# A change to a kernel

A Trainium2 kernel in raw Bass. Each change is traced through the code before it is run; then its result is given, and at the end why.

## The inputs

From the reference program:

~~~python
kernel_name = 'mk_xattn_seq_d2_seqx_r4_f3f353'
~~~

The reference program's inputs, by name, type and shape:

~~~text
x: float32 [8, 100, 512]
ctx_2048: float32 [8, 361, 512]
L0_xattn_w_q: float32 [512, 512]
L0_xattn_w_k: float32 [512, 512]
L0_xattn_w_v: float32 [512, 512]
L0_xattn_w_o: float32 [512, 512]
L0_xattn_alpha: float32 []
L1_xattn_ln1_scale: float32 [512]
L1_xattn_ln1_offset: float32 [512]
L1_xattn_wq1: float32 [512, 2048]
L1_xattn_bq1: float32 [2048]
L1_xattn_wk1: float32 [512, 2048]
L1_xattn_bk1: float32 [2048]
L1_xattn_wv1: float32 [512, 2048]
L1_xattn_bv1: float32 [2048]
L1_xattn_wo1: float32 [2048, 512]
L1_xattn_bo1: float32 [512]
L1_xattn_bias_k1: float32 [1, 1, 16, 128]
L1_xattn_bias_v1: float32 [1, 1, 16, 128]
L1_xattn_ln2_scale: float32 [512]
L1_xattn_ln2_offset: float32 [512]
L1_xattn_wq2: float32 [512, 2048]
L1_xattn_bq2: float32 [2048]
L1_xattn_wk2: float32 [512, 2048]
L1_xattn_bk2: float32 [2048]
L1_xattn_wv2: float32 [512, 2048]
L1_xattn_bv2: float32 [2048]
L1_xattn_wo2: float32 [2048, 512]
L1_xattn_bo2: float32 [512]
L1_xattn_bias_k2: float32 [1, 1, 16, 128]
L1_xattn_bias_v2: float32 [1, 1, 16, 128]
L1_xattn_ln_mlp_scale: float32 [512]
L1_xattn_ln_mlp_offset: float32 [512]
L1_xattn_w_fc1: float32 [512, 2048]
L1_xattn_b_fc1: float32 [2048]
L1_xattn_w_fc2: float32 [2048, 512]
L1_xattn_b_fc2: float32 [512]
~~~

## The kernel

This version passes the check below. Parts that the changes do not touch are left out, as marked.

~~~python
from contextlib import ExitStack
import numpy as np
import concourse.bass as bass
from concourse import mybir
F32 = mybir.dt.float32
F32R = mybir.dt.float32r
ACT = mybir.ActivationFunctionType
ALU = mybir.AluOpType
AX_X = mybir.AxisListType.X
P = 128
B, L, D = 8, 100, 512
S = 361
T = S + 1
H = 16
DC = D // P
HALVES = 2
TURNS = HALVES
NB = B // HALVES
N = NB * L
NQ = N // 2
# ... lines 21 to 23 left out
PAIRS = H // 2
STEPS = 2 * NB
# ... lines 26 to 31 left out
Y_BANKS = (5, 6, 3, 4, 5, 6, 7, 3)
WQ, WK, WV, WO = range(4)
SCALE_COL, OFFSET_COL, RES_COL = range(3)
def build(nc, xT_d, ctxT_d, ctx_d, l0w_d, alpha_d, pair_w_d, cols_d, rows_d, norm_d, mlp_w_d, mlp_b_d, out_d):
    with ExitStack() as ctx:
        def sb(name, shape, dt=F32, stack=ctx):
            return stack.enter_context(nc.sbuf_tensor(name, shape, dt))
        def split(name, shape, stack=ctx):
            return sb(name + "_hi", shape, F32R, stack), sb(name + "_lo", shape, F32R, stack)
        def sem(name):
            return ctx.enter_context(nc.semaphore(name))
        ident = sb("ident", [P, P])
        mean_w = sb("mean_w", [P, P])
        zero_col = sb("zero_col", [P, 1])
# ... lines 46 to 56 stand in the diff
        c_hi, c_lo = split("ctxT", [P, DC, NB * T])
        r_hi, r_lo = split("ctx_rows", [P, NB * 3, D])
        with ExitStack() as before_turns:
# ... lines 60 to 83 stand in the diff
            rstd = sb("rstd", [P, 2, NQ], F32, norm)
        with ExitStack() as mlp:
            gelu = sb("gelu", [P, 2, N], F32, mlp)
            g_hi, g_lo = split("g", [P, 2, N], mlp)
            x_next = sb("x_next", [P, DC, N], F32, mlp)
            w1_hi, w1_lo = split("w1", [P, 2, D], mlp)
            w2_hi, w2_lo = split("w2", [P, 2, D], mlp)
            y_out = sb("y_out", [P, DC, N], F32, mlp)
        u_hi, u_lo = split("u", [P, DC, 2, N])
# ... lines 93 to 104 stand in the diff
        def sems(names):
            return [sem(n) for n in names.split()]
        const_ready, const0, x_ready = sems("const_ready const0 x_ready")
        alpha_ld, cols_ld, mlp_b_ld, ct_ld, cr_clear = sems("alpha_ld cols_ld mlp_b_ld ct_ld cr_clear")
        x_ld = [sem(f"x_ld{j}") for j in range(2)]
        xn_ld = sem("xn_ld")
        cr_ld = sem("cr_ld")
        l0w_ld = [sem(f"l0w_ld{j}") for j in range(2 * DC)]
        x_hi_s, x_lo_s, ct_hi_s, ct_lo_s, cr_hi_s, cr_lo_s = sems("x_hi_s x_lo_s ct_hi_s ct_lo_s cr_hi_s cr_lo_s")
# ... lines 114 to 121 stand in the diff
        vb_ld, dv_s, dv_hi_s, dv_lo_s = sems("vb_ld dv_s dv_hi_s dv_lo_s")
        bq_ready, bk_ready, bv_ready, kcol_hi, kcol_lo = sems("bq_ready bk_ready bv_ready kcol_hi kcol_lo")
        q_mm, q_hi_s, q_lo_s, k_mm, k_hi_s, k_lo_s = sems("q_mm q_hi_s q_lo_s k_mm k_hi_s k_lo_s")
        s_mm, s_max, s_neg, s_exp, s_rcp, s_norm = sems("s_mm s_max s_neg s_exp s_rcp s_norm")
        pt_mm, pt_hi_s, pt_lo_s, pb_s, u_mm, u_hi_s, u_lo_s = sems("pt_mm pt_hi_s pt_lo_s pb_s u_mm u_hi_s u_lo_s")
        o_mm, o_hi_s, o_lo_s, y_mm, y_add = sems("o_mm o_hi_s o_lo_s y_mm y_add")
        mstage_ld = [sem(f"mstage_ld{j}") for j in range(4)]
        w1_hi_s, w2_hi_s, w1_ready, w2_ready, mlp_b_ready = sems("w1_hi_s w2_hi_s w1_ready w2_ready mlp_b_ready")
        g_mm, g_gelu, g_hi_s, g_lo_s, m_mm, m_add = sems("g_mm g_gelu g_hi_s g_lo_s m_mm m_add")
# ... lines 131 to 135 left out
        def chunk(ap, c):
            return ap[:, c * P:(c + 1) * P]
        def piece(n):
            return slice(n * NQ, (n + 1) * NQ)
        def added(half, l):
            return half * (LAYERS * PAIRS * 8) + l * (PAIRS * 8) + TURNS * DC
        def batch(b):
            return slice(b * L, (b + 1) * L)
# ... lines 144 to 244 left out
        def _(pool):
            def copy(out, in_):
                return nc.gpsimd.tensor_tensor(out, in_, zero_col[0:in_.shape[0], :].broadcast_to(tuple(in_.shape)), ALU.add)
# ... lines 248 to 255 left out
            def ctx_rows_lo(b, done):
                pool.wait_ge(cr_hi_s, done + 1)
                nc.gpsimd.tensor_tensor(r_lo[0:CH, 3 * b:3 * b + 3, :], cr_stage[0:CH, :, :],
                                        r_hi[0:CH, 3 * b:3 * b + 3, :].bitcast(F32), ALU.subtract).then_inc(cr_lo_s, 1)
            def split_one(hi, lo, slot, u, hi_s, done, pairs_before):
                copy(hi, stage[slot][:, u, :]).then_inc(hi_s, 1)
                pool.wait_ge(hi_s, pairs_before * 2 + (u + 1))
                nc.gpsimd.tensor_tensor(lo, stage[slot][:, u, :], hi.bitcast(F32), ALU.subtract).then_inc(done, 1)
# ... lines 264 to 272 left out
            with pool.Fori(0, HALVES) as half:
                with pool.Fori(0, LAYERS) as l:
# ... lines 275 to 287 left out
                    def split_wv(pair, first):
                        pool.wait_ge(stage_ld[0], (pg + pair) * 32 + 16)
                        for u in range(2):
                            wait(pool, o_mm, (pg + pair) * 2, u - 1, first)
                            split_one(wv_hi[:, u, :], wv_lo[:, u, :], 0, u, wv_hi_s, wv_done, pg + pair)
                    def split_wo(pair, u, first):
                        if u == 0:
# ... lines 295 to 313 stand in the diff
                        split_wk(pair + 1, False)
                        split_wv(pair, first)
                    split_pair(0, True, False)
                    split_pair(1, False, False)
                    with pool.Fori(2, PAIRS - 1) as pair:
# ... lines 319 to 325 stand in the diff
                    pool.wait_ge(w1_hi_s, fb + (k + 1))
                    nc.gpsimd.tensor_tensor(w1_lo[:, k % 2, :], mlp_stage[k % 4][:, 0, :],
                                            w1_hi[:, k % 2, :].bitcast(F32), ALU.subtract).then_inc(w1_ready, 1)
                def w2_low(fb, k):
                    pool.wait_ge(w2_hi_s, fb + (k + 1))
                    nc.gpsimd.tensor_tensor(w2_lo[:, k % 2, :], mlp_stage[k % 4][:, 1, :],
                                            w2_hi[:, k % 2, :].bitcast(F32), ALU.subtract).then_inc(w2_ready, 1)
# ... lines 333 to 348 left out
        def _(pe):
            def mm3(out, w_hi, w_lo, x_hi, x_lo, start=True, stop=True):
                pe.matmul(out, w_hi, x_hi, start=start, stop=False)
                pe.matmul(out, w_hi, x_lo, start=False, stop=False)
                return pe.matmul(out, w_lo, x_hi, start=False, stop=stop)
            def product(out, w_hi, w_lo, x_hi, x_lo):
                for c in range(DC):
                    mm = mm3(out, w_hi(c), w_lo(c), x_hi(c), x_lo(c), start=(c == 0), stop=(c == DC - 1))
                return mm
            def single_head():
                for j in range(2):
                    for c in range(DC):
                        pe.wait_ge(l0w_ld[j * DC + c], 32)
                        for g in range(DC):
                            mm = pe.matmul(bank[j * DC + g], chunk(l0w[2 * j][:, c, :], g), l0w[2 * j + 1][:, c, :],
                                           start=(c == 0), stop=(c == DC - 1))
                            if c == DC - 1:
                                mm.then_inc(lw_mm, 1)
                def scores0(turn, b):
                    pe.wait_ge(ct_lo_s, turn * NB + b + 1)
# ... lines 369 to 371 left out
                for turn in range(TURNS):
                    xs_hi, xs_lo = ((h_hi, h_lo), (x1_hi, x1_lo))[turn]
                    pe.wait_ge(x_lo_s, turn + 1)
                    if turn == 0:
                        pe.wait_ge(lw_lo, DC)
                    else:
                        pe.wait_ge(y_add, DC)
                    for m in range(DC):
                        product(bank[m][:, 0:N], lambda c: chunk(qk_hi[:, c, :], m), lambda c: chunk(qk_lo[:, c, :], m),
# ... lines 381 to 387 stand in the diff
                        pe.wait_ge(ls_norm, done + 1)
                        for t, (t0, rows) in enumerate(CHUNKS):
                            mm = pe.transpose(bank[6][0:rows, t * L:(t + 1) * L], prob0[0:L, t0:t0 + rows],
                                              ident[0:L, 0:L])
                        mm.then_inc(lp_mm, 1)
                        if b + 1 < NB:
# ... lines 394 to 398 left out
                        for m in range(DC):
                            for t, (_, rows) in enumerate(CHUNKS):
                                mm = mm3(bank[7][:, m * L:(m + 1) * L], chunk(r_hi[0:rows, 3 * b + t, :], m),
                                         chunk(r_lo[0:rows, 3 * b + t, :], m), p0_hi[0:rows, t, :], p0_lo[0:rows, t, :],
                                         start=(t == 0), stop=(t == 2))
                        mm.then_inc(lu_mm, 1)
                    pe.wait_ge(lu_lo, turn * NB + NB)
                    for m in range(DC):
                        product(bank[m][:, 0:N], lambda c: chunk(vo_hi[:, c, :], m), lambda c: chunk(vo_lo[:, c, :], m),
                                lambda c: h_hi[:, c, :], lambda c: h_lo[:, c, :]).then_inc(ld_mm, 1)
            def norm_sums(k2, between=None):
                for n in range(2):
                    for c in range(DC):
                        mm = pe.matmul(bank[5 + n][:, 0:NQ], mean_w[:, :], xT[:, c, piece(n)], start=(c == 0),
                                       stop=(c == DC - 1))
                    mm.then_inc(n_mean, 1)
                if between is not None:
                    between()
                for n in range(2):
                    pe.wait_ge(n_sq, k2 + n + 1)
                    for c in range(DC):
                        mm = pe.matmul(bank[3 + n][:, 0:NQ], mean_w[:, :], sq[:, n, c, :], start=(c == 0),
                                       stop=(c == DC - 1))
                    mm.then_inc(n_var, 1)
            def layer(half, l):
# ... lines 424 to 437 left out
                pe.wait_ge(n_lo, half * 6 + l * 2 + 2)
                pe.wait_ge(cr_lo_s, ctx_parts(half))
                def queries(pair2, u, r):
                    pe.wait_ge(wq_done, pair2 + (u + 1))
                    product(bank[R_BANK + r][:, 0:N], lambda c: chunk(wq_hi[:, u, :], c), lambda c: chunk(wq_lo[:, u, :], c),
                            lambda c: h_hi[:, c, :], lambda c: h_lo[:, c, :]).then_inc(q_mm, 1)
                def prob_rows(st, i, first):
                    pe.wait_ge(s_norm, st + (i + 1))
                    wait(pe, pt_lo_s, st, i, first)
                    for t, (t0, rows) in enumerate(CHUNKS):
                        mm = pe.transpose(bank[PT_BANK][0:rows, t * L:(t + 1) * L], prob[0:L, t0:t0 + rows],
                                          ident[0:L, 0:L])
                    mm.then_inc(pt_mm, 1)
                def attend(st, b, first, added_before=None):
                    pe.wait_ge(pt_lo_s, st + (2 * b + 2))
                    if added_before is not None:
                        pe.wait_ge(y_add, added_before)
                    for m in range(DC):
                        if m % 2 == 0:
                            wait(pe, u_lo_s, st, 2 * b - 1 + m // 2, first)
                        out = bank[U_BANK + m // 2][:, (m % 2) * 2 * L:(m % 2 + 1) * 2 * L]
                        for t, (_, rows) in enumerate(CHUNKS):
                            mm = mm3(out, chunk(r_hi[0:rows, 3 * b + t, :], m), chunk(r_lo[0:rows, 3 * b + t, :], m),
# ... lines 461 to 478 stand in the diff
                    for m in range(DC):
                        y = u * DC + m
                        if st is not None and y in (2, 3, 7):
                            pe.wait_ge(u_lo_s, st + {2: 1, 3: 2, 7: 3}[y])
# ... lines 483 to 489 stand in the diff
                    st = pg * STEPS
                    ya = added(half, l) + (pair - 1) * 8
                    for i in range(STEPS):
                        if not (first and i < 2):
                            keys(pair, i, first)
                        if i == 0:
                            if not first:
                                attend((pg - 1) * STEPS, 2, False, ya)
                            queries(pg * 2, 0, 1)
                        if i == 1:
                            queries(pg * 2, 1, 0)
# ... lines 501 to 507 stand in the diff
                            project(pg, ya, 0, st)
                        if i == 7 and not first:
                            project(pg, ya, 1, st)
# ... lines 511 to 516 left out
                def scores_at(pg, i, first):
# ... lines 518 to 523 left out
                    mm3(bank[S_BANK][0:L, 0:T], q_hi[:, u, batch(b)], q_lo[:, u, batch(b)],
                        k_hi[:, u, :], k_lo[:, u, :]).then_inc(s_mm, 1)
                ends_apart(pe, PAIRS, pair_steps)
                end = ph * PAIRS + (PAIRS - 1)
                ya = added(half, l) + (PAIRS - 1) * 8
# ... lines 529 to 537 stand in the diff
                pe.wait_ge(x_ready, x_is(half, LAYERS))
                norm_sums(half * 6 + 4)
                pe.wait_ge(n_lo, half * 6 + 6)
# ... lines 541 to 565 left out
        def _(act):
            def copy(out, in_):
                return nc.scalar.activation(out, in_, ACT.Copy)
            def split_ctx_hi(b, done):
                act.wait_ge(ct_ld, done * 16 + 16)
                copy(c_hi[:, :, b * T + 1:(b + 1) * T], ct_stage[:, :, :]).then_inc(ct_hi_s, 1)
                act.wait_ge(cr_ld, done * 48 + 48)
                copy(r_hi[0:CH, 3 * b:3 * b + 3, :], cr_stage[0:CH, :, :]).then_inc(cr_hi_s, 1)
            def single_head():
# ... lines 575 to 578 left out
                def weights_hi(j):
                    for g in range(j * DC, j * DC + DC):
                        act.wait_ge(lw_mm, g + 1)
                        copy((qk_hi, vo_hi)[j][:, g % DC, :], bank[g]).then_inc(lw_hi, 1)
                def queries_hi(turn):
                    for m in range(DC):
                        act.wait_ge(lq_mm, turn * DC + m + 1)
                        copy(q2_hi[:, m, :], bank[m][:, 0:N]).then_inc(lq_hi, 1)
                def exp0(turn, b):
                    act.wait_ge(ls_neg, turn * NB + b + 1)
# ... lines 589 to 591 left out
                def batches(turn, between):
                    exp0(turn, 0)
                    for b in range(NB):
                        act.wait_ge(lp_mm, turn * NB + b + 1)
                        copy(p0_hi[0:CH, :, :].rearrange("p t q -> p (t q)"), bank[6][0:CH, 0:3 * L]).then_inc(lp_hi, 1)
                        if b + 1 < NB:
                            exp0(turn, b + 1)
                        act.wait_ge(lu_mm, turn * NB + b + 1)
                        copy(h_hi[:, :, batch(b)], bank[7][:, 0:DC * L].rearrange("p (m q) -> p m q", q=L))\
                            .then_inc(lu_hi, 1)
                        between(b)
                act.wait_ge(x_ld[0], 16)
                copy(h_hi[:, :, :], xT[:, :, :]).then_inc(x_hi_s, 1)
                split_ctx_hi(0, 0)
                split_ctx_hi(1, 1)
                weights_hi(0)
# ... lines 608 to 620 stand in the diff
                after_squares()
                for n in range(2):
# ... lines 623 to 632 stand in the diff
                    pg = ph * PAIRS + pair
                    st = pg * STEPS
                    u = i % 2
                    act.wait_ge(k_mm, st + (i + 1))
                    if i == 0:
                        act.wait_ge(bk_ready, pg + 1)
# ... lines 639 to 645 stand in the diff
                    act.wait_ge(s_neg, st + (i + 1))
                    wait(act, pt_mm, st, i, first)
                    stat = stats[0:L, i % 2, :]
                    nc.scalar.activation(prob[0:L, :], bank[S_BANK][0:L, 0:T], ACT.Exp, bias=stat[:, 1:2],
                                         scale=HEAD_SCALE, accum_out=stat[:, 2:3]).then_inc(s_exp, 1)
                def prob_hi(pg, i, first):
                    b, u = divmod(i, 2)
                    act.wait_ge(pt_mm, pg * STEPS + (i + 1))
                    if u == 0:
                        wait(act, pb_s, pg * NB, b, first)
                    copy(pT_hi[0:CH, :, u, :], bank[PT_BANK][0:CH, 0:3 * L].rearrange("p (t q) -> p t q", q=L))\
                        .then_inc(pt_hi_s, 1)
                def attended_hi(st, b):
                    for a in range(2):
                        act.wait_ge(u_mm, st + (2 * b + a + 1))
                        copy(u_hi[:, 2 * a:2 * a + 2, :, batch(b)],
                             bank[U_BANK + a][:, 0:4 * L].rearrange("p (m u q) -> p m u q", u=2, q=L)).then_inc(u_hi_s, 1)
                def outputs_hi(pg, u):
# ... lines 664 to 672 stand in the diff
                    if u == 0:
                        act.wait_ge(bq_ready, pg + 1)
                    nc.scalar.activation(q_hi[:, u, :], bank[R_BANK + r][:, 0:N], ACT.Identity,
                                         bias=bq_c[:, u:u + 1]).then_inc(q_hi_s, 1)
                def pair_steps(pair, first, last):
                    pg = ph * PAIRS + pair
# ... lines 679 to 704 left out
                end = ph * PAIRS + (PAIRS - 1)
# ... lines 706 to 712 left out
            def mlp_block(half):
                def w1_high(quad, k, first):
                    act.wait_ge(mstage_ld[k % 4], half * (QUADS * 16) + (quad + k // 4) * 16 + 16)
                    wait(act, g_mm, half * FB + quad * 4, k - 1, first)
                    copy(w1_hi[:, k % 2, :], mlp_stage[k % 4][:, 0, :]).then_inc(w1_hi_s, 1)
                def w2_high(quad, k, first):
                    act.wait_ge(mstage_ld[k % 4], half * (QUADS * 16) + (quad + k // 4) * 16 + 16)
                    wait(act, m_mm, (half * FB + quad * 4) * DC, (k - 1) * DC, first)
                    copy(w2_hi[:, k % 2, :], mlp_stage[k % 4][:, 1, :]).then_inc(w2_hi_s, 1)
                def first_weights():
# ... lines 723 to 729 stand in the diff
                    for u in range(4):
                        act.wait_ge(g_mm, fb + (u + 1))
                        act.wait_ge(mlp_b_ready, fb + (u + 1))
                        wait(act, g_lo_s, fb, u - 1, first)
                        nc.scalar.activation(gelu[:, u % 2, :], bank[u % 2][:, 0:N], ACT.Gelu,
                                             bias=mlp_b_c[:, u % 2:u % 2 + 1])\
# ... lines 736 to 738 left out
                        copy(g_hi[:, u % 2, :], gelu[:, u % 2, :]).then_inc(g_hi_s, 1)
# ... lines 740 to 743 left out
                        b = {(True, False, 1): 1, (False, True, 0): 2, (False, True, 2): 3}.get((first, last, u))
                        if b is not None:
                            split_ctx_hi(b, half * NB + (TURNS * NB + b))
# ... lines 747 to 753 stand in the diff
                mlp_block(half)
        @block.vector
        def _(dve):
            sub = ALU.subtract
            def low(out, value, hi):
                return nc.vector.tensor_tensor(out, value, hi.bitcast(F32), sub)
            def low_biased(out, value, bias, hi):
                return nc.vector.scalar_tensor_tensor(out=out, in0=value, scalar=bias, in1=hi.bitcast(F32), op0=ALU.add,
                                                      op1=sub)
            def block_done():
                nc.vector.memset(flag[:, :], 0.0).then_inc(x_ready, 1)
            def maxima(st, scores, scale, mm, max_s, neg_s, count):
                dve.wait_ge(mm, count)
                nc.vector.reduce_max(st[:, 0:1], scores, AX_X).then_inc(max_s, 1)
                dve.wait_ge(max_s, count)
                nc.vector.tensor_scalar(st[:, 1:2], st[:, 0:1], -scale, None, ALU.mult).then_inc(neg_s, 1)
            def normalise(st, p, exp_s, rcp_s, norm_s, count):
                dve.wait_ge(exp_s, count)
                nc.vector.reciprocal(st[:, 3:4], st[:, 2:3]).then_inc(rcp_s, 1)
                dve.wait_ge(rcp_s, count)
                nc.vector.tensor_scalar(p, p, st[:, 3:4], None, ALU.mult).then_inc(norm_s, 1)
            def split_ctx_lo(b, done):
                dve.wait_ge(ct_hi_s, done + 1)
                ctx_b = slice(b * T + 1, (b + 1) * T)
# ... lines 778 to 784 stand in the diff
                        low((qk_lo, vo_lo)[j][:, g % DC, :], bank[g], (qk_hi, vo_hi)[j][:, g % DC, :]).then_inc(lw_lo, 1)
                def queries_lo(turn):
                    for m in range(DC):
                        dve.wait_ge(lq_hi, turn * DC + m + 1)
                        low(q2_lo[:, m, :], bank[m][:, 0:N], q2_hi[:, m, :]).then_inc(lq_lo, 1)
# ... lines 790 to 794 left out
                def batches(turn, between):
                    softmax0(turn, 0)
                    for b in range(NB):
                        dve.wait_ge(lp_hi, turn * NB + b + 1)
                        low(p0_lo[0:CH, :, :].rearrange("p t q -> p (t q)"), bank[6][0:CH, 0:3 * L],
                            p0_hi[0:CH, :, :].rearrange("p t q -> p (t q)")).then_inc(lp_lo, 1)
                        if b + 1 < NB:
                            softmax0(turn, b + 1)
                        dve.wait_ge(lu_hi, turn * NB + b + 1)
                        low(h_lo[:, :, batch(b)], bank[7][:, 0:DC * L].rearrange("p (m q) -> p m q", q=L),
                            h_hi[:, :, batch(b)]).then_inc(lu_lo, 1)
                        between(b)
                def residual(turn, x):
                    for m in range(DC):
                        dve.wait_ge(ld_mm, turn * DC + m + 1)
                        nc.vector.scalar_tensor_tensor(out=xT[:, m, :], in0=bank[m][:, 0:N], scalar=alpha_col[:, 0:1],
                                                       in1=x[:, m, :], op0=ALU.mult, op1=ALU.add).then_inc(y_add, 1)
                dve.wait_ge(x_hi_s, 1)
                low(h_lo[:, :, :], xT[:, :, :], h_hi[:, :, :]).then_inc(x_lo_s, 1)
                split_ctx_lo(0, 0)
                split_ctx_lo(1, 1)
# ... lines 816 to 830 stand in the diff
                block_done()
            def norm_dve(k2, norms, between):
                for n in range(2):
# ... lines 834 to 861 stand in the diff
                    src = cols[:, kind, bass.ds(l * H + (pair * 2 + u), n)]
                    return nc.vector.tensor_scalar(out, src, 0.0, None, ALU.add).then_inc(ready, 1)
                def keys_lo(pair, i):
                    pg = ph * PAIRS + pair
# ... lines 866 to 869 left out
                    if i < 2:
                        column(k_hi[:, u, 0:1], BIAS_K, pair, kcol_hi, 1, u)
                        dve.wait_ge(kcol_hi, pg * 2 + (u + 1))
                        low(k_lo[:, u, 0:1], cols[:, BIAS_K, bass.ds(l * H + (pair * 2 + u), 1)], k_hi[:, u, 0:1])\
                            .then_inc(kcol_lo, 1)
# ... lines 875 to 880 stand in the diff
                def prob_lo(pg, i):
                    b, u = divmod(i, 2)
                    dve.wait_ge(pt_hi_s, pg * STEPS + (i + 1))
                    low(pT_lo[0:CH, :, u, :], bank[PT_BANK][0:CH, 0:3 * L].rearrange("p (t q) -> p t q", q=L),
# ... lines 885 to 892 stand in the diff
                        low(u_lo[:, 2 * a:2 * a + 2, :, batch(b)],
                            bank[U_BANK + a][:, 0:4 * L].rearrange("p (m u q) -> p m u q", u=2, q=L),
# ... lines 895 to 901 stand in the diff
                        dve.wait_ge(y_mm, pg * 8 + (y - 7))
                        nc.vector.tensor_tensor(xT[:, m, :], bank[Y_BANKS[y]][:, 0:N], xT[:, m, :], ALU.add)\
                          .then_inc(y_add, 1)
                def pair_steps(pair, first, last):
                    pg = ph * PAIRS + pair
                    st = pg * STEPS
                    for i in range(STEPS):
# ... lines 909 to 921 left out
                        if i == 2:
                            if not last:
                                dve.wait_ge(q_lo_s, pg * 2 + 2)
# ... lines 925 to 930 stand in the diff
                            outputs_lo(pg, 0)
                        if i == 4 or i == 6:
                            attended_lo(st, i // 2 - 2)
                        if i == 5 and not first:
                            add_pieces(pg, 0)
                            outputs_lo(pg, 1)
# ... lines 937 to 946 left out
                def first_keys():
                    dve.wait_ge(bk_ready, ph * PAIRS + 1)
# ... lines 949 to 953 left out
                ends_apart(dve, PAIRS, pair_steps)
                end = ph * PAIRS + (PAIRS - 1)
                attended_lo(end * STEPS, 2)
# ... lines 957 to 968 stand in the diff
            def mlp_block(half):
                nc.vector.memset(cr_stage[:, :, :], 0.0).then_inc(cr_clear, 1)
                norm_dve(half * 6 + 4, half * 3 + 2, lambda: None)
                def bias(f, u):
                    nc.vector.tensor_scalar(mlp_b_c[:, u % 2:u % 2 + 1], mlp_b[:, bass.ds(f, 1)], 0.0, None, ALU.add)\
                      .then_inc(mlp_b_ready, 1)
                def gate_lo(fb, u):
                    dve.wait_ge(g_hi_s, fb + (u + 1))
                    low(g_lo[:, u % 2, :], gelu[:, u % 2, :], g_hi[:, u % 2, :]).then_inc(g_lo_s, 1)
                def mlp_dve(quad, first, last):
                    fb = half * FB + quad * 4
                    for u in range(4):
# ... lines 981 to 986 left out
                        for m in range(DC):
                            dve.wait_ge(m_mm, fb * DC + (u * DC + m + 1))
                            nc.vector.tensor_tensor((y_out if last and u == 3 else xT)[:, m, :], bank[2 + m][:, 0:N],
                                                    xT[:, m, :], ALU.add).then_inc(m_add, 1)
# ... lines 991 to 993 left out
                bias(0, 0)
                bias(1, 1)
                split_ctx_lo(0, half * NB + TURNS * NB)
                gate_lo(half * FB, 0)
                ends_apart(dve, QUADS, mlp_dve)
# ... lines 999 to 1004 stand in the diff
            dve.wait_ge(mlp_b_ld, 16)
            with dve.Fori(0, HALVES) as half:
# ... lines 1007 to 1053 left out
~~~

## The check

Each version is built for the chip and then run in the instruction-level simulator with its race detector on. The run must end, and the outputs must be finite and agree with the reference within bounds. A version can fail by a data race, a semaphore race, a deadlock, NaN or inf, wrong values, a read of memory that it has not written, or a refusal by the build. The simulator fills memory that was never written with NaN and refuses most reads of bytes that still belong to an earlier tile. The race detector takes semaphore waits and drains, with what follows from them, as order. Queue order serves between TensorE's matmuls and transposes, except in the row-tile case below; on another engine it does not order a compute instruction's write after an earlier compute instruction's read, whatever the distance. It also counts as data races, when nothing orders them, two engines on one PSUM bank and 32-partition quadrant, reads included; two matmuls from different row tiles of one tiling mode into one bank and quadrant; and two Pool instructions in which different Q7 cores both read or both write the same 16 partitions, the cores being counted from each operand's start partition. A wait on an engine's compute instruction covers its earlier compute instructions. Most reads of SBUF or PSUM bytes last written under another tensor's name are refused, padding included.

## Change 1, to the kernel above

~~~diff
--- before.py
+++ after.py
@@ -46,11 +46,14 @@
         eps_col = sb("eps_col", [P, 1])
         alpha_col = sb("alpha_col", [P, 1])
         flag = sb("flag", [P, 1])
+        unused = sb("unused", [P, 1])
         stats = sb("stats", [P, 2, 4])
         norm_p = sb("norm_p", [P, DC, 3])
         cols = sb("cols", [P, 4, LAYERS * H])
         bq_c, bk_c, bv_c = (sb(n, [P, 2]) for n in ("bq_c", "bk_c", "bv_c"))
         mlp_b = sb("mlp_b", [P, FB])
+        dv3 = sb("dv3", [65, 2 * P], F32R)
+        pb3 = sb("pb3", [65, 2, N], F32R)
         mlp_b_c = sb("mlp_b_c", [P, 2])
         xT = sb("xT", [P, DC, N])
         h_hi, h_lo = split("h", [P, DC, N])
@@ -60,24 +63,24 @@
             l0w = [sb(f"l0w{j}", [P, DC, D], F32, before_turns) for j in range(4)]
         with ExitStack() as second_turn:
             x1 = sb("x1", [P, DC, N], F32, second_turn)
+            prob0 = sb("prob0", [P, T], F32, second_turn)
+            p0_hi, p0_lo = split("p0", [P, 3, L], second_turn)
             x1_hi, x1_lo = split("x1", [P, DC, N], second_turn)
         with ExitStack() as first_block:
             sb("l0w_space", [P, 4 * DC * D], F32, first_block)
             qk_hi, qk_lo = split("w_qk", [P, DC, D], first_block)
             vo_hi, vo_lo = split("w_vo", [P, DC, D], first_block)
             q2_hi, q2_lo = split("q2", [P, DC, N], first_block)
-            prob0 = sb("prob0", [P, T], F32, first_block)
-            p0_hi, p0_lo = split("p0", [P, 3, L], first_block)
             ct_stage = sb("ct_stage", [P, DC, S], F32, first_block)
             cr_stage = sb("cr_stage", [P, 3, D], F32, first_block)
         with ExitStack() as mlp_only:
             more_stages = [sb(f"stage{j}", [P, 2, D], F32, mlp_only) for j in (2, 3)]
         wv_hi, wv_lo = split("wv", [P, 2, D])
+        wo_hi, wo_lo = split("wo", [P, D])
         stage = [sb(f"stage{j}", [P, 2, D]) for j in range(2)]
         mlp_stage = stage + more_stages
         wq_hi, wq_lo = split("wq", [P, 2, D])
         wk_hi, wk_lo = split("wk", [P, 2, D])
-        wo_hi, wo_lo = split("wo", [P, D])
         with ExitStack() as norm:
             cen = sb("cen", [P, 2, DC, NQ], F32, norm)
             sq = sb("sq", [P, 2, DC, NQ], F32, norm)
@@ -93,12 +96,10 @@
         pT_hi, pT_lo = split("pT", [P, 3, 2, L])
         prob = sb("prob", [P, T])
         q_hi, q_lo = split("q", [P, 2, N])
-        o_hi, o_lo = split("o", [P, N])
+        o_hi, o_lo = split("o", [P, 2, N])
         k_hi, k_lo = split("k", [P, 2, T])
-        pb_hi, pb_lo = split("pb", [1, 2, N])
         vb_rows = sb("vb_rows", [1, 2, 2 * P])
         dv = sb("dv", [1, 2 * P])
-        dv_hi, dv_lo = split("dvs", [1, 2 * P])
         psum = ctx.enter_context(nc.psum_tensor("psum", [P, 8, 512], F32))
         bank = [psum[:, j, :] for j in range(8)]
         K_BANK, S_BANK, PT_BANK, U_BANK, R_BANK = 0, 1, 2, 3, 5
@@ -114,8 +115,8 @@
         lw_mm, lw_hi, lw_lo, lq_mm, lq_hi, lq_lo = sems("lw_mm lw_hi lw_lo lq_mm lq_hi lq_lo")
         ls_mm, ls_max, ls_neg, ls_exp, ls_rcp, ls_norm = sems("ls_mm ls_max ls_neg ls_exp ls_rcp ls_norm")
         lp_mm, lp_hi, lp_lo, lu_mm, lu_hi, lu_lo, ld_mm = sems("lp_mm lp_hi lp_lo lu_mm lu_hi lu_lo ld_mm")
-        norm_ld, n_mean, n_cen, n_sq, n_var, n_sd, n_rstd, n_scaled, n_full, n_hi, n_lo, n_res = sems(
-            "norm_ld n_mean n_cen n_sq n_var n_sd n_rstd n_scaled n_full n_hi n_lo n_res")
+        norm_ld, n_mean, n_cen, n_sq, n_var, n_sd, n_rstd, n_scaled, n_by_scale, n_hi, n_lo, n_res = sems(
+            "norm_ld n_mean n_cen n_sq n_var n_sd n_rstd n_scaled n_by_scale n_hi n_lo n_res")
         stage_ld = [sem(f"stage_ld{j}") for j in range(2)]
         wq_hi_s, wk_hi_s, wv_hi_s, wo_hi_s = sems("wq_hi_s wk_hi_s wv_hi_s wo_hi_s")
         wq_done, wk_done, wv_done, wo_done = sems("wq_done wk_done wv_done wo_done")
@@ -295,19 +296,9 @@
                             pool.wait_ge(stage_ld[0], (pg + pair) * 32 + 32)
                         wait(pool, y_mm, (pg + pair) * 8, 4 * u, first)
                         split_one(wo_hi[:, :], wo_lo[:, :], 0, u, wo_hi_s, wo_done, pg + pair)
-                    def bias_rows(pair):
-                        pool.wait_ge(vb_ld, (pg + pair) * 16 + 16)
-                        nc.gpsimd.tensor_tensor(dv[:, :], vb_rows[:, 1, :], vb_rows[:, 0, :], ALU.subtract)\
-                          .then_inc(dv_s, 1)
-                        pool.wait_ge(dv_s, pg + pair + 1)
-                        copy(dv_hi[:, :], dv[:, :]).then_inc(dv_hi_s, 1)
-                        pool.wait_ge(dv_hi_s, pg + pair + 1)
-                        nc.gpsimd.tensor_tensor(dv_lo[:, :], dv[:, :], dv_hi[:, :].bitcast(F32), ALU.subtract)\
-                          .then_inc(dv_lo_s, 1)
                     def split_pair(pair, first, last):
                         if not first:
                             split_wo(pair - 1, 0, isinstance(pair, int) and pair == 1)
-                            bias_rows(pair - 1)
                         split_wq(pair + 1, False)
                         if not first:
                             split_wo(pair - 1, 1, False)
@@ -319,7 +310,6 @@
                         split_pair(pair, False, False)
                     split_pair(PAIRS - 1, False, True)
                     split_wo(PAIRS - 1, 0, False)
-                    bias_rows(PAIRS - 1)
                     split_wo(PAIRS - 1, 1, False)
                 pool.wait_ge(x_ready, x_is(half, LAYERS))
                 def w1_low(fb, k):
@@ -381,7 +371,7 @@
                                 lambda c: xs_hi[:, c, :], lambda c: xs_lo[:, c, :]).then_inc(lq_mm, 1)
                     pe.wait_ge(lw_lo, 8)
                     pe.wait_ge(lq_lo, turn * DC + DC)
-                    pe.wait_ge(const_ready, 5)
+                    pe.wait_ge(const_ready, 7)
                     scores0(turn, 0)
                     for b in range(NB):
                         done = turn * NB + b
@@ -461,18 +451,19 @@
                                      pT_hi[0:rows, t, :, :], pT_lo[0:rows, t, :, :], start=(t == 0), stop=(t == 2))
                         if m % 2 == 1:
                             mm.then_inc(u_mm, 1)
-                def outputs(pg):
-                    pe.wait_ge(u_lo_s, pg * STEPS)
+                def outputs_part(pg, u, b0, b1):
+                    columns = slice(b0 * L, b1 * L)
+                    out = bank[R_BANK + 1 + u][:, columns]
+                    pe.wait_ge(u_lo_s, pg * STEPS - (STEPS - 2 * b1))
                     pe.wait_ge(dv_lo_s, pg)
-                    pe.wait_ge(pb_s, pg * NB)
-                    for u in range(2):
-                        pe.wait_ge(wv_done, pg * 2 - 1 + u)
-                        out = bank[R_BANK + 1 + u][:, 0:N]
-                        for c in range(DC):
-                            mm3(out, chunk(wv_hi[:, u, :], c), chunk(wv_lo[:, u, :], c), u_hi[:, c, u, :], u_lo[:, c, u, :],
-                                start=(c == 0), stop=False)
-                        mm3(out, dv_hi[0:1, u * P:(u + 1) * P], dv_lo[0:1, u * P:(u + 1) * P], pb_hi[0:1, u, :],
-                            pb_lo[0:1, u, :], start=False, stop=True).then_inc(o_mm, 1)
+                    pe.wait_ge(pb_s, pg * NB - (NB - b1))
+                    pe.wait_ge(wv_done, pg * 2 - 1 + u)
+                    for c in range(DC):
+                        mm3(out, chunk(wv_hi[:, u, :], c), chunk(wv_lo[:, u, :], c), u_hi[:, c, u, columns],
+                            u_lo[:, c, u, columns], start=(c == 0), stop=False)
+                    mm = pe.matmul(out, dv3[:, u * P:(u + 1) * P], pb3[:, u, columns], start=False, stop=True)
+                    if b1 == NB:
+                        mm.then_inc(o_mm, 1)
                 def project(pg, ya, u, st=None):
                     pe.wait_ge(o_lo_s, pg * 2 - 1 + u)
                     pe.wait_ge(wo_done, pg * 2 - 1 + u)
@@ -483,7 +474,7 @@
                         before = {4: 0, 5: 1, 7: 2}.get(y)
                         if before is not None:
                             pe.wait_ge(y_add, ya + (before + 1))
-                        mm3(bank[Y_BANKS[y]][:, 0:N], chunk(wo_hi, m), chunk(wo_lo, m), o_hi[:, :], o_lo[:, :])\
+                        mm3(bank[Y_BANKS[y]][:, 0:N], chunk(wo_hi, m), chunk(wo_lo, m), o_hi[:, u, :], o_lo[:, u, :])\
                             .then_inc(y_mm, 1)
                 def pair_steps(pair, first, last):
                     pg = ph * PAIRS + pair
@@ -501,7 +492,8 @@
                         if i == 2 and not first:
                             attend((pg - 1) * STEPS, 3, False)
                         if i == 3 and not first:
-                            outputs(pg)
+                            for head in range(2):
+                                outputs_part(pg, head, 0, NB)
                         if i == 4 or i == 6:
                             attend(st, i // 2 - 2, first, ya + 4 if i == 6 and not first else None)
                         if i == 5 and not first:
@@ -529,9 +521,12 @@
                 attend(end * STEPS, 2, False, ya)
                 prob_rows(end * STEPS, STEPS - 2, False)
                 scores_at(end, STEPS - 1, False)
+                for u in range(2):
+                    outputs_part(end + 1, u, 0, NB - 1)
                 prob_rows(end * STEPS, STEPS - 1, False)
                 attend(end * STEPS, 3, False)
-                outputs(end + 1)
+                for u in range(2):
+                    outputs_part(end + 1, u, NB - 1, NB)
                 project(end + 1, ya, 0)
                 project(end + 1, ya, 1)
             def mlp_block(half):
@@ -608,13 +603,18 @@
                 split_ctx_hi(2, 2)
                 weights_hi(1)
                 queries_hi(0)
-                split_ctx_hi(3, 3)
-                act.wait_ge(x_ld[1], 16)
-                copy(x1_hi[:, :, :], x1[:, :, :]).then_inc(x_hi_s, 1)
-                batches(0, lambda b: split_ctx_hi(b, NB + b))
+                def beside_first(b):
+                    split_ctx_hi((b + 3) % NB, 3 + b)
+                    if b == 1:
+                        act.wait_ge(x_ld[1], 16)
+                        copy(x1_hi[:, :, :], x1[:, :, :]).then_inc(x_hi_s, 1)
+                batches(0, beside_first)
                 queries_hi(1)
-                batches(1, lambda b: None)
-            def norm_act(k2, after_squares, after_roots):
+                batches(1, lambda b: split_ctx_hi(3, 7) if b == 0 else None)
+            def load_table(function):
+                nc.scalar.activation(unused[:, :], eps_col[:, :], function)
+            def norm_act(k2, after_squares, after_roots, next_function):
+                load_table(ACT.Sqrt)
                 for n in range(2):
                     act.wait_ge(n_cen, k2 + n + 1)
                     nc.scalar.activation(sq[:, n, :, :], cen[:, n, :, :], ACT.Square).then_inc(n_sq, 1)
@@ -623,10 +623,14 @@
                     act.wait_ge(n_var, k2 + n + 1)
                     nc.scalar.activation(rstd[:, n, :], bank[3 + n][:, 0:NQ], ACT.Sqrt, bias=eps_col[:, :])\
                       .then_inc(n_sd, 1)
+                load_table(next_function)
                 after_roots()
                 for n in range(2):
-                    act.wait_ge(n_full, k2 + n + 1)
-                    copy(h_hi[:, :, piece(n)], cen[:, n, :, :]).then_inc(n_hi, 1)
+                    act.wait_ge(n_scaled, k2 + n + 1)
+                    for c in range(DC):
+                        h = nc.scalar.activation(h_hi[:, c, piece(n)], cen[:, n, c, :], ACT.Identity,
+                                                 bias=norm_p[:, c, OFFSET_COL:OFFSET_COL + 1])
+                    h.then_inc(n_hi, 1)
             def layer(half, l):
                 ph = half * LAYERS + l
                 def keys_hi(pair, i, first):
@@ -639,7 +643,7 @@
                     wait(act, s_mm, st, i - 1, first)
                     nc.scalar.activation(k_hi[:, u, 1:T], bank[K_BANK][:, 1:T], ACT.Identity,
                                          bias=bk_c[:, u:u + 1]).then_inc(k_hi_s, 1)
-                norm_act(half * 6 + l * 2, lambda: keys_hi(0, 0, True), lambda: None)
+                norm_act(half * 6 + l * 2, lambda: keys_hi(0, 0, True), lambda: None, ACT.Exp)
                 act.wait_ge(n_lo, half * 6 + l * 2 + 2)
                 act.wait_ge(landed, half * (DC * 16) + 16)
                 def exps(st, i, first):
@@ -664,9 +668,7 @@
                     act.wait_ge(o_mm, pg * 2 - 1 + u)
                     if u == 0:
                         act.wait_ge(bv_ready, pg)
-                    else:
-                        act.wait_ge(y_mm, pg * 8 - 4)
-                    nc.scalar.activation(o_hi[:, :], bank[R_BANK + 1 + u][:, 0:N], ACT.Identity,
+                    nc.scalar.activation(o_hi[:, u, :], bank[R_BANK + 1 + u][:, 0:N], ACT.Identity,
                                          bias=bv_c[:, u:u + 1]).then_inc(o_hi_s, 1)
                 def q_hi_of(pg, u, r):
                     act.wait_ge(q_mm, pg * 2 + (u + 1))
@@ -723,7 +725,7 @@
                     w1_high(0, 0, True)
                     w2_high(0, 0, True)
                     w1_high(0, 1, True)
-                norm_act(half * 6 + 4, lambda: None, first_weights)
+                norm_act(half * 6 + 4, lambda: None, first_weights, ACT.Gelu)
                 act.wait_ge(n_lo, half * 6 + 6)
                 def mlp_act(quad, first, last):
                     fb = half * FB + quad * 4
@@ -747,7 +749,7 @@
                 split_ctx_hi(0, half * NB + TURNS * NB)
                 ends_apart(act, QUADS, mlp_act)
             single_head()
-            act.wait_ge(const_ready, 5)
+            act.wait_ge(const_ready, 7)
             with act.Fori(0, HALVES) as half:
                 with act.Fori(0, LAYERS) as l:
                     layer(half, l)
@@ -778,7 +780,6 @@
                 low(c_lo[:, :, ctx_b], ct_stage[:, :, :], c_hi[:, :, ctx_b]).then_inc(ct_lo_s, 1)
             def single_head():
                 nc.vector.memset(cr_stage[:, :, :], 0.0).then_inc(cr_clear, 1)
-                nc.vector.memset(prob0[:, 0:1], 0.0)
                 def weights_lo(j):
                     for g in range(j * DC, j * DC + DC):
                         dve.wait_ge(lw_hi, g + 1)
@@ -816,15 +817,18 @@
                 weights_lo(0)
                 split_ctx_lo(2, 2)
                 weights_lo(1)
+                nc.vector.memset(prob0[:, 0:1], 0.0)
                 queries_lo(0)
-                split_ctx_lo(3, 3)
-                dve.wait_ge(x_hi_s, 2)
-                low(x1_lo[:, :, :], x1[:, :, :], x1_hi[:, :, :]).then_inc(x_lo_s, 1)
-                batches(0, lambda b: split_ctx_lo(b, NB + b))
+                def beside_first(b):
+                    split_ctx_lo((b + 3) % NB, 3 + b)
+                    if b == 1:
+                        dve.wait_ge(x_hi_s, 2)
+                        low(x1_lo[:, :, :], x1[:, :, :], x1_hi[:, :, :]).then_inc(x_lo_s, 1)
+                batches(0, beside_first)
                 dve.wait_ge(alpha_ld, 16)
                 residual(0, xT)
                 queries_lo(1)
-                batches(1, lambda b: None)
+                batches(1, lambda b: split_ctx_lo(3, 7) if b == 0 else None)
                 dve.wait_ge(landed, 16)
                 residual(1, x1)
                 dve.wait_ge(y_add, TURNS * DC)
@@ -834,28 +838,31 @@
                     dve.wait_ge(n_mean, k2 + n + 1)
                     mean = bank[5 + n][:, 0:NQ].unsqueeze(1).broadcast_to((P, DC, NQ))
                     nc.vector.tensor_tensor(cen[:, n, :, :], xT[:, :, piece(n)], mean, sub).then_inc(n_cen, 1)
+                between()
                 dve.wait_ge(norm_ld, norms * 16 + 16)
-                dve.wait_ge(n_cen, k2 + 2)
+                for n in range(2):
+                    dve.wait_ge(n_sq, k2 + n + 1)
+                    for c in range(DC):
+                        f = nc.vector.tensor_scalar(cen[:, n, c, :], cen[:, n, c, :],
+                                                    norm_p[:, c, SCALE_COL:SCALE_COL + 1], None, ALU.mult)
+                    f.then_inc(n_by_scale, 1)
+                for n in range(2):
+                    dve.wait_ge(n_sd, k2 + n + 1)
+                    nc.vector.reciprocal(rstd[:, n, :], rstd[:, n, :]).then_inc(n_rstd, 1)
+                    dve.wait_ge(n_by_scale, k2 + n + 1)
+                    dve.wait_ge(n_rstd, k2 + n + 1)
+                    r = rstd[:, n, :].unsqueeze(1).broadcast_to((P, DC, NQ))
+                    nc.vector.tensor_tensor(cen[:, n, :, :], cen[:, n, :, :], r, ALU.mult).then_inc(n_scaled, 1)
+                for n in range(2):
+                    dve.wait_ge(n_hi, k2 + n + 1)
+                    for c in range(DC):
+                        f = low_biased(h_lo[:, c, piece(n)], cen[:, n, c, :], norm_p[:, c, OFFSET_COL:OFFSET_COL + 1],
+                                       h_hi[:, c, piece(n)])
+                    f.then_inc(n_lo, 1)
                 for c in range(DC):
                     r = nc.vector.tensor_scalar(xT[:, c, :], xT[:, c, :], norm_p[:, c, RES_COL:RES_COL + 1], None,
                                                 ALU.add)
                 r.then_inc(n_res, 1)
-                between()
-                for n in range(2):
-                    dve.wait_ge(n_sd, k2 + n + 1)
-                    nc.vector.reciprocal(rstd[:, n, :], rstd[:, n, :]).then_inc(n_rstd, 1)
-                    dve.wait_ge(n_rstd, k2 + n + 1)
-                    r = rstd[:, n, :].unsqueeze(1).broadcast_to((P, DC, NQ))
-                    nc.vector.tensor_tensor(cen[:, n, :, :], cen[:, n, :, :], r, ALU.mult).then_inc(n_scaled, 1)
-                    dve.wait_ge(n_scaled, k2 + n + 1)
-                    for c in range(DC):
-                        f = nc.vector.tensor_scalar(cen[:, n, c, :], cen[:, n, c, :],
-                                                    norm_p[:, c, SCALE_COL:SCALE_COL + 1],
-                                                    norm_p[:, c, OFFSET_COL:OFFSET_COL + 1], ALU.mult, ALU.add)
-                    f.then_inc(n_full, 1)
-                for n in range(2):
-                    dve.wait_ge(n_hi, k2 + n + 1)
-                    low(h_lo[:, :, piece(n)], cen[:, n, :, :], h_hi[:, :, piece(n)]).then_inc(n_lo, 1)
             def layer(half, l):
                 ph = half * LAYERS + l
                 def column(out, kind, pair, ready, n=2, u=0):
@@ -875,6 +882,14 @@
                 def queries_lo(pg, u, r):
                     dve.wait_ge(q_hi_s, pg * 2 + (u + 1))
                     low_biased(q_lo[:, u, :], bank[R_BANK + r][:, 0:N], bq_c[:, u:u + 1], q_hi[:, u, :]).then_inc(q_lo_s, 1)
+                def bias_rows(pairs_done):
+                    dve.wait_ge(vb_ld, pairs_done * 16)
+                    nc.vector.tensor_tensor(dv[:, :], vb_rows[:, 1, :], vb_rows[:, 0, :], sub).then_inc(dv_s, 1)
+                    dve.wait_ge(dv_s, pairs_done)
+                    nc.vector.tensor_copy(dv3[0:1, :], dv[:, :])
+                    nc.vector.tensor_copy(dv3[32:33, :], dv[:, :]).then_inc(dv_hi_s, 1)
+                    dve.wait_ge(dv_hi_s, pairs_done)
+                    low(dv3[64:65, :], dv[:, :], dv3[0:1, :]).then_inc(dv_lo_s, 1)
                 def softmax(st, i):
                     maxima(stats[0:L, i % 2, :], bank[S_BANK][0:L, 0:T], HEAD_SCALE, s_mm, s_max, s_neg, st + (i + 1))
                     normalise(stats[0:L, i % 2, :], prob[0:L, :], s_exp, s_rcp, s_norm, st + (i + 1))
@@ -885,8 +900,9 @@
                         pT_hi[0:CH, :, u, :]).then_inc(pt_lo_s, 1)
                     if u == 1:
                         dve.wait_ge(pt_lo_s, pg * STEPS + (i + 1))
-                        nc.vector.tensor_copy(pb_hi[0:1, :, batch(b)], pT_hi[0:1, 0, :, :].bitcast(F32))
-                        nc.vector.tensor_copy(pb_lo[0:1, :, batch(b)], pT_lo[0:1, 0, :, :].bitcast(F32)).then_inc(pb_s, 1)
+                        for row, part in ((0, pT_hi), (32, pT_lo), (64, pT_hi)):
+                            kept = nc.vector.tensor_copy(pb3[row:row + 1, :, batch(b)], part[0:1, 0, :, :].bitcast(F32))
+                        kept.then_inc(pb_s, 1)
                 def attended_lo(st, b):
                     for a in range(2):
                         dve.wait_ge(u_hi_s, st + (2 * b + a + 1))
@@ -895,7 +911,7 @@
                             u_hi[:, 2 * a:2 * a + 2, :, batch(b)]).then_inc(u_lo_s, 1)
                 def outputs_lo(pg, u):
                     dve.wait_ge(o_hi_s, pg * 2 - 1 + u)
-                    low_biased(o_lo[:, :], bank[R_BANK + 1 + u][:, 0:N], bv_c[:, u:u + 1], o_hi[:, :]).then_inc(o_lo_s, 1)
+                    low_biased(o_lo[:, u, :], bank[R_BANK + 1 + u][:, 0:N], bv_c[:, u:u + 1], o_hi[:, u, :]).then_inc(o_lo_s, 1)
                 def add_pieces(pg, u):
                     for m in range(DC):
                         y = u * DC + m
@@ -925,6 +941,7 @@
                                 column(bq_c[:, :], BQ, pair + 1, bq_ready)
                             if not first:
                                 column(bv_c[:, :], BV, pair - 1, bv_ready)
+                                bias_rows(pg)
                                 attended_lo((pg - 1) * STEPS, 3)
                         if i == 3 and not first:
                             dve.wait_ge(bv_ready, pg)
@@ -957,12 +974,13 @@
                 prob_lo(end, STEPS - 2)
                 softmax(end * STEPS, STEPS - 1)
                 column(bv_c[:, :], BV, PAIRS - 1, bv_ready)
+                bias_rows(end + 1)
                 prob_lo(end, STEPS - 1)
                 attended_lo(end * STEPS, 3)
                 dve.wait_ge(bv_ready, end + 1)
                 outputs_lo(end + 1, 0)
+                outputs_lo(end + 1, 1)
                 add_pieces(end + 1, 0)
-                outputs_lo(end + 1, 1)
                 add_pieces(end + 1, 1)
                 dve.wait_ge(y_add, added(half, l) + PAIRS * 8)
                 block_done()
@@ -999,6 +1017,8 @@
                 dve.wait_ge(m_add, half * (FB * DC) + FB * DC)
                 nc.vector.tensor_copy(xT[:, :, :], x_next[:, :, :]).then_inc(x_ready, 1)
             nc.vector.memset(mean_w[:, :], 1.0 / D).then_inc(const_ready, 1)
+            nc.vector.memset(dv3[:, :].bitcast(F32), 0.0).then_inc(const_ready, 1)
+            nc.vector.memset(pb3[:, :, :].bitcast(F32), 0.0).then_inc(const_ready, 1)
             nc.vector.memset(eps_col[:, :], EPS).then_inc(const_ready, 1)
             single_head()
             dve.wait_ge(cols_ld, 16)
~~~

### Trace

1. Hunks in order.
- Allocation: `unused`, `dv3 [65,2P]`, `pb3 [65,2,N]` are new. `prob0` and `p0` move to `second_turn`, `wo` moves before `stage`, `o` doubles, `pb` and `dvs` go.
- Semaphores: `n_full` becomes `n_by_scale`.
- Pool: `bias_rows` leaves.
- `const_ready` waits go from 5 to 7.
- PE: `outputs_part` on banks 6 and 7, one K=65 bias matmul, split over batches at the layer end; `project` reads `o[:, u, :]`.
- ACT: context splits reordered, `load_table`, `h_hi` with bias, `y_mm` wait dropped in `outputs_hi`.
- DVE: `prob0` memset later, splits reordered, norm reordered, `bias_rows` and the `pb3` copies added, end order changed, two memsets added.

2. Overlay bytes per partition, from the start of `l0w`. `second_turn`: x1 0–6400, prob0 –7848, p0 –10288, x1_hi –16704, x1_lo –23104. Later tensors: stage2/3 0–8192, wv –16384, wo –20480, stage0 –24576, stage1 –28672, wq –36864, wk –45056, norm/mlp/u from 45056. `first_block`: qk 32768–49152, vo –65536, q2 –78336, ct_stage –84112, cr_stage 84128–90272. The highest persistent use falls by `pb` and grows by `o` and the two new tensors, so growth is small.

3. Does the `prob0` memset hit live `l0w`? It follows `weights_lo(1)`, whose `dve.wait_ge(lw_hi, g + 1)` reaches 8, behind `lw_mm` 8. PE has finished `l0w` by then. ACT writes `x1_hi` and `p0_hi` after `weights_hi(1)` too. Closed.

4. Does stage1 still miss `second_turn`? It starts at 24576, above 23104, so moving `wo` preserves that gap. Old wq was 24576–32768; new wq reaches into qk_hi (32768–36864). wv now covers p0 as well as x1_hi. The first Pool splits' gates are in omitted lines 264–287. The printed code does not show those writes coming early; this remains a risk, not a finding.

5. `y_out` is 77440–83840 and now covers more of ct_stage. The old ct_stage began 3904 bytes higher, at 82240, so `y_out` already overlapped it. ACT's last split is at u=2 and `y_out` is written only for `last and u == 3`. DVE's matching split is omitted. o is 83304–89704 and k –95496. The `cr_stage` memset comes after `dve.wait_ge(y_add, ...)`, so PE's reads of o have ended. k_hi's first write waits for `k_mm`, whose keys need Pool weights issued in half 1 after Pool's `cr_stage` read in the previous MLP. These close as far as the printed lines reach.

6. Context order. `(b + 3) % NB, 3 + b` gives (3,3), (0,4), (1,5), (2,6), then (3,7). `done` still rises 0..7 and batches cycle 0,1,2,3,0,1,2,3. Batch 0 is overwritten at b=1, after `lu_mm` 2. Batch 3 is first scored after `ct_lo_s` 4, supplied at b=0; PE reaches that score at b=2. In turn 1 the count 8 is supplied at b=0. `x1_hi` comes at b=1 and PE uses it only in turn 1. No cycle.

7. Constants. The two new memsets raise `const_ready` from 5 to 7, matching both changed waits. Rows 1–31 and 33–63 of `dv3` and `pb3` are therefore written as zero before PE uses them.

8. K=65 product. `dv3` rows 0, 32, 64 hold hi, hi, lo; `pb3` rows hold hi, lo, hi. The sum is hi·hi + hi·lo + lo·hi, the same three terms as `mm3`. Starts 0, 32 and 64 are quadrant starts. `low(dv3[64:65, :], dv[:, :], dv3[0:1, :])` has both SBUF inputs at partition 0, so the different-quadrant hazard in the Trainium skill's VectorE page does not arise.

9. DVE `bias_rows` for pg=1: `vb_ld` 16, `dv_s` 1, `dv_hi_s` 1, then `dv_lo_s` 1. PE waits `dv_lo_s` pg. Is `dv3` rewritten while PE reads it? Before the next pair DVE waits `o_hi_s` pg·2, behind `o_mm` of both heads, which covers the bias matmuls and the old reads of `dv`. `pb3` batch 0 of a later pair waits for `pt_hi_s`, fed by `pt_mm`. The position of `prob_rows` around step 3 is omitted, but `outputs_part` sits exactly where `outputs` did.

10. Layer end, PAIRS=8, end+1=8 in the first layer. First parts wait `u_lo_s` 64-(8-6)=62, `pb_s` 32-1=31, `wv_done` 15 and 16, `dv_lo_s` 8. DVE supplies 62 with `attended_lo(end * STEPS, 2)`. It gives `dv_lo_s` after softmax 7, whose scores PE issues before the parts. No deadlock. Is bank 6 or 7 still being read? `attend(..., ya)` has waited for all earlier pieces. Queries in bank 6 ended before the scores.

11. The second parts start at columns 300–400 in the same bank. The PSUM page says `first_mm` clears bits over the bank but not data. Columns 0–300 form a finished group, so nothing further accumulates there and their values stay. `o_mm` rises only at `b1 == NB`, so ACT and DVE do not read a bank between the parts and wv is not released early.

12. Dropping `y_mm` in `outputs_hi`: head 1 has its own `o` slot. Reuse next pair waits `o_mm`, later on PE than both `project` calls. DVE's reads of `o_hi` are covered through `o_lo_s`. Final DVE order `outputs_lo` 0, 1, then additions: project 0 uses banks 5, 6, 3, 4, while head 1 sits in bank 7; project 1 waits for its `o_lo_s`. Closed.

13. Norm. Scaling `cen` in place waits `n_sq`, so ACT has read it. The multiply waits `n_by_scale` and `n_rstd`; ACT waits `n_scaled`. ACT's `norm_p` read is behind DVE's `norm_ld`. Value is cen·scale·rstd + offset, as before. The `xT` update follows `n_sq` k2+2, which covers `n_cen` and both mean groups. RES_COL is now read after `n_lo`; if the omitted norm load is gated by `n_lo`, that would race. The gate is not printed.

14. `between()` now precedes the `norm_ld` wait and the `xT` update. It needs keys from PE and `k_hi` from ACT, both issued after means and squares, neither shown to need `n_res`. `unused` is rewritten, but `n_sq` → `n_var` and later `n_hi` → `n_lo` order the writes. `eps_col` is written before the first load.

15. No printed line gives a fault. Riskiest new access is the early write to banks 6 and 7, closed by `pe.wait_ge(y_add, added_before)` and the late `o_mm`. The residual risk lies in omitted gates for moved overlays and `norm_p`. A pass is forecast, with a data race as the main alternative.

Verdict before the run: it passes the check (chance of passing: 66 in 100).

### Result

The version failed with a data race.

~~~text
RaceCondition: Single-core race (core 0)
READ(xT) without proper synchronization with prior op WRITE(xT) which is DVE instruction #838, but this READ is only synchronized with DVE instructions through #837.
Prior Instruction I-5799 : DVE TensorTensor wait:S[y_mm]>=R[DVE_tmp_5796] out=[dt.float32@xT_set+800:[[1600, 128], [1, 400]]] in=[dt.float32@psum_set+1536:[[4096, 128], [1, 400]], dt.float32@xT_set+800:[[1600, 128], [1, 400]]] op=AluOpType.add  update:S[y_add]++1
Current Instruction I-5815 : DVE TensorTensor wait:S[y_mm]>=R[DVE_tmp_5812] out=[dt.float32@xT_set+800:[[1600, 128], [1, 400]]] in=[dt.float32@psum_set+3584:[[4096, 128], [1, 400]], dt.float32@xT_set+800:[[1600, 128], [1, 400]]] op=AluOpType.add  update:S[y_add]++1
~~~

## Trying a fix

Both instructions are adds of `add_pieces` at layer end. The prior one reads `psum_set+1536`, bank 3, and writes `xT` column block 2: piece y=2, DVE #838. The current one uses bank 7 and the same block: y=6. Its `y_mm` wait reaches PE, which last waited for `y_add` `ya + 2` before y=5, hence #837. Piece y=7 has the same gap to y=3, since PE waits only for `ya + 3`. Formerly `outputs_lo(end + 1, 1)` stood between the groups, so its `o_lo_s`, awaited by `project`, covered adds 0 to 3. The change moved it ahead of both. A repair can complete four adds before the second group: `added(half, l) + PAIRS * 8 - DC`. A DVE wait there keeps the new order; in the pair steps `outputs_lo(pg, 1)` still stands after the first group.

~~~diff
--- before.py
+++ after.py
@@ -982,4 +982,5 @@
                 outputs_lo(end + 1, 1)
                 add_pieces(end + 1, 0)
+                dve.wait_ge(y_add, added(half, l) + PAIRS * 8 - DC)
                 add_pieces(end + 1, 1)
                 dve.wait_ge(y_add, added(half, l) + PAIRS * 8)
~~~

The count is `ya + 4`, reached exactly by the four adds already issued, so pieces 4 to 7 all follow their earlier writes of `xT`. No deadlock arises: those adds need only `project(end + 1, ya, 0)`, whose `o_lo_s` was given before. Later increments are ordered after the wait. No space is used. The remaining risk is a second fault after the first layer, in the reordered norm, the MLP overlays or the second half. Chance of passing: 83 in 100.

The patched version failed with a data race.

~~~text
RaceCondition: Single-core race (core 0)
WRITE(k_lo) without proper synchronization with prior op READ(cr_stage) which is Pool instruction #318, but this WRITE is only synchronized with Pool instructions through #317.
Prior Instruction I-982 :  PL TensorTensor wait:S[cr_hi_s]>=R[Pool_tmp_979] out=[dt.float32r@ctx_rows_lo_set+4608:[[6144, 121], [1, 1536]]] in=[dt.float32@cr_stage_set:[[1536, 121], [1, 1536]], dt.float32@ctx_rows_hi_set+4608:[[6144, 121], [1, 1536]]] op=AluOpType.subtract  update:S[cr_lo_s]++1
[cut]
~~~

### A second try, on top of the first

The first fault is gone and another shows; no count of the first patch takes part. `k_lo` writes over `cr_stage` after Pool #318, whose output offset 4608 = 3 * 1536 makes it batch 3; its register wait makes the MLP likely. The writer's line is cut. `more_stages` closes before `wv`, so from `l0w` `k_hi` is 81536-84432, `k_lo` 84448-87344, `cr_stage` 84128-90272. Moving `prob0`, `p0` and doubling `o` caused this; earlier `k_lo` ended at 84144, `cr_stage` began at 88032. `split_wk(pair + 1, False)` on the last pair likely prepares the next layer's keys, so in half 1 `wk_done` precedes #318. PE's `cr_lo_s` wait follows `n_lo`, likely after the first keys. DVE, and ACT for the tail of `k_hi` head 1, need `half * NB + TURNS * NB` splits. Waits need no space.

~~~diff
--- before.py
+++ after.py
@@ -634,4 +634,5 @@
             def layer(half, l):
                 ph = half * LAYERS + l
+                act.wait_ge(cr_lo_s, half * NB + TURNS * NB)
                 def keys_hi(pair, i, first):
                     pg = ph * PAIRS + pair
@@ -866,4 +867,5 @@
             def layer(half, l):
                 ph = half * LAYERS + l
+                dve.wait_ge(cr_lo_s, half * NB + TURNS * NB)
                 def column(out, kind, pair, ready, n=2, u=0):
                     src = cols[:, kind, bass.ds(l * H + (pair * 2 + u), n)]
~~~

The count is 8 in half 0 and 12 in half 1, one per split of context rows, so both engines write `k` only after Pool's last read of `cr_stage`. Those splits need `cr_hi_s`, which ACT gives before the layer, so a deadlock is unlikely. Later increments follow the waits. The risk is another moved overlay, such as `vb_rows` or the first turn buffers, or a Pool order in left-out lines. Chance of passing: 77 in 100.

The patched version passed the check.

The run confirms that the patched version meets no race in the simulator; it was not run on a chip. The `y_add` wait cures the first fault. The second is cured with more order than needed: the two waits stand at every layer start, and in the first layer of a half, the only one in which their count may still be missing, they put the norm's work on ACT behind Pool's splits too, where this fault needs only the writes to `k` held back. The early `split_wk` and the first keys standing before PE's `cr_lo_s` wait are guesses at left-out lines, and no run tested either engine's wait alone.

## Why change 1 failed

First fault: DVE queue order does not serve, by the stated check, and a `y_mm` wait brings only what PE had waited for. Before the change the lines were protected by head 1's `o_lo_s`, given after the first four adds and awaited in `project`.

Second fault: tensors placed over the same bytes need order between the last use under one name and the first write under the other. Before the change the addresses protected `k_lo`: it ended 3888 bytes below `cr_stage`. Removing `prob0` and `p0` lowers `cr_stage` by 3904 and doubling `o` raises `k` by 3200. Doubling `o` alone leaves a gap, of 688 bytes; removing `prob0` and `p0` alone already makes the two overlap, by 16 bytes, and both together overlap by more.

On a chip harm is not expected from the first fault: the VectorE page's measured stale reads vanish with one intervening DVE op, and three adds (y=3, 4, 5) intervene. Not run there.

The trace in hindsight. Step 12 failed: its "Closed." tested PSUM banks and `o` slots, and assumed that DVE's second read of each `xT` slice stayed ordered after the first write. Asking what `o_lo_s` of head 1 covered before and after the move would have shown what was lost.

Steps 2, 4 and 5 failed on the overlay. `more_stages` closes before `wv` is allocated, so `wv` starts at 0, and every later tensor lies about 8192 bytes below the step's figure. Step 4's "Closed"-like gap is not there: `stage1` is 16384–20480, inside `second_turn`, as it wholly was before (12288–16384 within 0–19200). It is `wk`, at 28672–36864, and not `wq`, that newly reaches into `qk_hi`. Step 5's `y_out` is 69248–75648 and misses `ct_stage`. Its k at "–95496" really ends at 87344, across `cr_stage`. Its reason, keys that need "Pool weights issued in half 1 after Pool's `cr_stage` read", did not hold: the second run found that read unordered.

Step 15's "No printed line gives a fault" is false too. The semaphore values of step 10 hold. Step 2's closing "so growth is small" does not: it leaves out the removed `dvs`. Per partition `pb` and `dvs` give back 6400 + 2048 bytes, while `o`, `dv3`, `pb3` and `unused` add 3200 + 1024 + 3200 + 4, so the highest use falls by about 1000 bytes.

To carry over. When an instruction that increments a semaphore is moved ahead of others on its engine, list the earlier instructions which a wait on it used to cover, and recount for each later access that conflicts with one of them (here the read-modify-writes of `xT[:, m, :]`) which remaining wait reaches the earlier access. When allocations move or grow, note where each stack closes, lay both sides of the overlay out again, and name the wait for every pair that newly overlaps.
